# A change to a kernel

A Trainium2 kernel in raw Bass. Each change is traced through the code before it is run; then its result is given, and at the end why.

## The inputs

From the reference program:

~~~python
kernel_name = 'mk_seq_preln_d2_jaxref_r8_26b24a'
~~~

The reference program's inputs, by name, type and shape:

~~~text
L0_attn_x: float32 [2, 1024, 128]
L0_attn_ln_scale: float32 [128]
L0_attn_ln_bias: float32 [128]
L0_attn_Wq: float32 [128, 1024]
L0_attn_Wkv: float32 [128, 512]
L0_attn_qn_scale: float32 [64]
L0_attn_qn_bias: float32 [64]
L0_attn_kn_scale: float32 [64]
L0_attn_kn_bias: float32 [64]
L0_attn_Wout: float32 [1024, 128]
L0_ffn_W1: float32 [8, 128, 512]
L0_ffn_b1: float32 [8, 512]
L0_ffn_W2: float32 [8, 512, 128]
L0_ffn_b2: float32 [8, 128]
L0_ffn_Wr: float32 [128, 8]
L0_ffn_br: float32 [8]
L0_ffn_gamma: float32 [128]
L0_ffn_beta: float32 [128]
L1_attn_key_in: float32 [256, 4, 128]
L1_attn_value_in: float32 [256, 4, 128]
L1_attn_ln_g: float32 [128]
L1_attn_ln_b: float32 [128]
L1_attn_Wu: float32 [256, 128]
L1_attn_bu: float32 [256]
L1_attn_Wv: float32 [256, 128]
L1_attn_bv: float32 [256]
L1_attn_Wb: float32 [128, 128]
L1_attn_bb: float32 [128]
L1_attn_qqw: float32 [128]
L1_attn_qqb: float32 [128]
L1_attn_qkw: float32 [128]
L1_attn_qkb: float32 [128]
L1_attn_lqw: float32 [128]
L1_attn_lqb: float32 [128]
L1_attn_lkw: float32 [128]
L1_attn_lkb: float32 [128]
L1_attn_Wo: float32 [128, 256]
L1_attn_bo: float32 [128]
L1_attn_w_rel: float32 [127]
L1_ffn_w_gate: int32 [384, 128]
L1_ffn_w_up: int32 [384, 128]
L1_ffn_w_down: int32 [128, 384]
~~~

## The kernel

This version passes the check below. Parts that the changes do not touch are left out, as marked.

~~~python
from contextlib import ExitStack
import numpy as np
import concourse.bass as bass
from concourse import mybir
F32 = mybir.dt.float32
F32R = mybir.dt.float32r
I32 = mybir.dt.int32
U32 = mybir.dt.uint32
ALU = mybir.AluOpType
ACT = mybir.ActivationFunctionType
AX_X = mybir.AxisListType.X
P = 128
BATCH, SEQ, DIM = 2, 1024, 128
TILES = SEQ // P
HEADS, GROUPS, DH = 16, 4, 64
INNER, KV = HEADS * DH, GROUPS * DH
NORMED = HEADS + GROUPS
QKV = INNER + 2 * KV
EXPERTS, HID, TOP = 8, 512, 2
FT = HID // P
EH, S = 256, 128
UVB = 2 * EH + S
CHUNK = 64
HID1 = 384
HT = HID1 // P
SCALE1 = 1.0 / 127.0
LN_EPS, ATT_EPS = 1e-5, 1e-6
TURNED = HEADS // 2 + GROUPS
UNITS = 4
BLOCKS = HEADS // 2 * TILES // 2
BODY = 4
BODIES = BLOCKS // BODY
QB = 2 * P
KR = DH + UNITS
LATE = 4
FIRST = 1
T = 4
CW = T * P
CHUNKS = BATCH * TILES // T
PAIRED = [0, 2, 1, 3]
LNS = 4 * CHUNKS
W_UVB, W_O, W_GATE, W_UP, W_DOWN, W_TILES = 0, 5, 7, 10, 13, 16
def column(v):
    return v.rearrange("(p a) -> p a", a=1)
def row(v):
    return v.rearrange("(a n) -> a n", a=1)
def everywhere(v, parts=P):
    return v.partition_broadcast(parts)
def over_last(t, n):
    return t.unsqueeze(2).broadcast_to([t.shape[0], t.shape[1], n])
def over_mid(t, m):
    return t.unsqueeze(1).broadcast_to([t.shape[0], m, t.shape[1]])
def build(nc, a, turn, out):
    with ExitStack() as ctx:
        def sb(name, shape, dt=F32, where=ctx):
            return where.enter_context(nc.sbuf_tensor(name, shape, dt))
        def sem(name):
            return ctx.enter_context(nc.semaphore(name))
        psum = ctx.enter_context(nc.psum_tensor("psum", [P, 4096], F32))
# ... lines 60 to 78 left out
def first_layer(nc, a, xv, x, ident, wt, psum, sb, sem, c):
    with ExitStack() as own:
        def mine(name, shape, dt=F32):
            return sb(name, shape, dt, own)
# ... lines 83 to 93 left out
        kh = mine("kh", [P, GROUPS, SEQ], F32R)
        kl = mine("kl", [P, GROUPS, SEQ], F32R)
        vb = mine("vb", [P, GROUPS, TILES, DH])
        qs = [mine(f"qs{i}", [P, UNITS, P], F32R) for i in range(BODY)]
        qm = [mine(f"qm{i}", [P, UNITS, P], F32R) for i in range(BODY)]
        kg = mine("kg", [P, SEQ], F32R)
        kgl = mine("kgl", [P, SEQ], F32R)
        vg = mine("vg", [P, TILES, DH])
        PT = TILES * 2 * QB
        space = mine("space", [P, 12 * SEQ])
# ... lines 104 to 106 left out
        ot = [work[:, (4 + i) * QB:(5 + i) * QB] for i in range(2)]
        rinv = work[:, 6 * QB:7 * QB]
        late = work[:, 7 * QB:9 * QB]
        xkeep = space[:, 11 * SEQ:]
        nmx = mine("nmx", [P, UNITS])
        raw = space[:, 7 * SEQ:9 * SEQ]
        rawi = space[:, 9 * SEQ:9 * SEQ + (W_TILES - W_GATE) * P].bitcast(I32)
        at = 0
        spaces = []
        for size in (NORMED * DH, SEQ, TURNED * P, TURNED * P, TURNED * P, NORMED * DH, NORMED * DH):
            spaces.append(space[:, at:at + size])
            at += size
        hsq = spaces[0]
        xnt = spaces[1]
        qn = spaces[2][:, 0:INNER].rearrange("p (h d) -> p h d", d=DH)
        kn = spaces[2][:, INNER:].rearrange("p (g t d) -> p g t d", t=2, d=DH)
        t1 = [t.rearrange("p (h q) -> p h q", q=P) for t in spaces[3:5]]
        qk_raw = spaces[5:7]
        cen = [space[:, (3 + i) * SEQ:(4 + i) * SEQ].rearrange("p (j d) -> p j d", d=DIM) for i in range(BATCH)]
        sq = [space[:, (5 + i) * SEQ:(6 + i) * SEQ] for i in range(BATCH)]
        x_in = [sem(f"x_in{b}") for b in range(BATCH)]
        w_in = sem("w_in")
        c_in = sem("c_in")
        shared_in = sem("shared_in")
        r_in = sem("r_in")
        ident_made = sem("ident_made")
        w_float = sem("w_float")
        w_turned = sem("w_turned")
        w_kept = sem("w_kept")
        dve_step = sem("dve_step")
        act_step = sem("act_step")
        pool_step = sem("pool_step")
        cen_made = sem("cen_made")
        sq_made = sem("sq_made")
        var_made = sem("var_made")
        root_made = sem("root_made")
        xn_made = sem("xn_made")
        xn_turned = sem("xn_turned")
        xnt_made = sem("xnt_made")
        w_centred = sem("w_centred")
        qkv_made = sem("qkv_made")
        hsq_made = sem("hsq_made")
        hvar_made = sem("hvar_made")
        hroot_made = sem("hroot_made")
        hsum = sem("hsum")
        raw_made = sem("raw_made")
        keep_made = sem("keep_made")
        kn_made = sem("kn_made")
        qn_made = sem("qn_made")
        v_made = sem("v_made")
        twin_made = sem("twin_made")
        qn_turned = sem("qn_turned")
        t1_keys_made = sem("t1_keys_made")
        t1_made = sem("t1_made")
        keys_high_made = sem("keys_high_made")
        high_made = sem("high_made")
        low_made = sem("low_made")
        keys_low_made = sem("keys_low_made")
        q_in = [sem(f"q_in{i}") for i in range(BODY)]
        k_in = [sem(f"k_in{i}") for i in range(4)]
        v_in = [sem(f"v_in{i}") for i in range(4)]
        scored = sem("scored")
        max_made = sem("max_made")
        max_turned = sem("max_turned")
        max_placed = sem("max_placed")
        key_scored = sem("key_scored")
        exp_made = sem("exp_made")
        pool_added = sem("pool_added")
        late_added = sem("late_added")
        pv_made = sem("pv_made")
        sums_made = sem("sums_made")
        rinv_made = sem("rinv_made")
        ot_made = sem("ot_made")
        y_made = sem("y_made")
        x_added = sem("x_added")
        small = [(c["gamma"][:, :], everywhere(a["L0_ffn_gamma"])), (c["beta"][:, :], everywhere(a["L0_ffn_beta"])),
                 (c["wr"][:, :], a["L0_ffn_Wr"]), (c["br"][:, :], row(a["L0_ffn_br"])),
                 (c["lng"][:, :], column(a["L1_attn_ln_g"])), (c["lnb"][:, :], column(a["L1_attn_ln_b"])),
                 (c["bo"][:, :], everywhere(a["L1_attn_bo"])),
                 (c["rel"][:, 0:1], everywhere(a["L1_attn_w_rel"][CHUNK - 1:CHUNK])),
                 (c["rel"][:, 1:2], everywhere(a["L1_attn_w_rel"][CHUNK - 2:CHUNK - 1])),
                 (c["rel"][:, 2:3], everywhere(a["L1_attn_w_rel"][CHUNK - 1:CHUNK]))]
        biases = [a["L1_attn_bu"][0:P], a["L1_attn_bu"][P:EH], a["L1_attn_bv"][0:P], a["L1_attn_bv"][P:EH], a["L1_attn_bb"]]
        small += [(c["uvb_bias"][:, e:e + 1], column(v)) for e, v in enumerate(biases)]
        small += [(c["qk_cols"][:, n:n + 1], column(a[f"L1_attn_{v}"])) for n, v in enumerate(("qqw", "qkw", "qqb", "qkb"))]
        mine_small = [(aln_s[:, :], column(a["L0_attn_ln_scale"])), (aln_b[:, :], column(a["L0_attn_ln_bias"])),
                      (wout[:, :, :], a["L0_attn_Wout"].rearrange("(h p) d -> p h d", p=P))]
        for half in range(2):
            rows = slice(half * DH, (half + 1) * DH)
            mine_small += [(qk_s[rows, 0:1], column(a["L0_attn_qn_scale"])), (qk_s[rows, 1:2], column(a["L0_attn_kn_scale"])),
                           (qk_o[rows, 0:1], column(a["L0_attn_qn_bias"])), (qk_o[rows, 1:2], column(a["L0_attn_kn_bias"]))]
        N_RAW, N_SMALL = 7, len(mine_small)
        scores = [psum[:, SEQ * i:SEQ * (i + 1)] for i in range(2)]
        key_scores = [psum[:, 2 * SEQ + 512 * i:2 * SEQ + 512 * (i + 1)] for i in range(2)]
        outp = [psum[:, 3 * SEQ + 512 * i:3 * SEQ + 512 * (i + 1)] for i in range(2)]
        qkv = psum[:, 0:QKV]
        qnt = psum[:, QKV:QKV + TURNED * P]
        def exists(beta, part, back):
            return {"first": beta >= back, "mid": True, "last": beta < back}[part]
        block = own.enter_context(nc.Block())
        @block.sync
        def _(sp):
            sp.dma_start(x[:, 0], xv[0]).then_inc(x_in[0], 16)
            sp.dma_start(x[:, 1], xv[1]).then_inc(x_in[1], 16)
            for dst, src in mine_small:
                sp.dma_start(dst, src).then_inc(c_in, 16)
            sp.dma_start(wqkv[:, 0:INNER], a["L0_attn_Wq"]).then_inc(w_in, 16)
            sp.dma_start(wqkv[:, INNER:QKV], a["L0_attn_Wkv"]).then_inc(w_in, 16)
            for dst, src in small:
                sp.dma_start(dst, src).then_inc(shared_in, 16)
            with sp.Fori(0, BATCH) as b:
                def load_q(i, beta, wait=True):
                    n = BODY * i + beta
                    to = beta % BODY
                    if wait:
                        sp.wait_ge(key_scored, (b * BLOCKS + n - BODY + 1) * TILES)
                    at = bass.ds(n * QB, QB)
                    for h in range(2):
                        rows, cols = slice(h * DH, (h + 1) * DH), slice(2 * h, 2 * h + 2)
                        high = qh[rows, :, :].bitcast(F32).rearrange("p h q -> p (h q)")[:, at]
                        low = ql[rows, :, :].bitcast(F32).rearrange("p h q -> p (h q)")[:, at]
                        for dst, src in ((qs[to][0:DH, cols, :], high), (qs[to][DH:P, cols, :], low), (qm[to][0:DH, cols, :], high)):
                            sp.dma_start(dst.rearrange("p u q -> p (u q)").bitcast(F32), src).then_inc(q_in[to], 16)
                def load_k(i, quarter, wait=True):
                    if wait:
                        sp.wait_ge(key_scored, (b * BLOCKS + BODY * i - 1) * TILES + 2 * quarter + 2)
                    at = slice(quarter * QB, (quarter + 1) * QB)
                    sp.dma_start(kg[:, at].bitcast(F32), kh[:, :, at].bitcast(F32)[:, bass.ds(i // 2, 1), :].rearrange("p g k -> p (g k)")).then_inc(k_in[quarter], 16)
                    sp.dma_start(kgl[0:KR, at].bitcast(F32), kl[0:KR, :, at].bitcast(F32)[:, bass.ds(i // 2, 1), :].rearrange("p g k -> p (g k)")).then_inc(k_in[quarter], 16)
                def load_v(i, quarter, wait=True):
                    if wait:
                        sp.wait_ge(pv_made, (b * BLOCKS + BODY * i - 1) * TILES + 2 * quarter + 2)
                    at = slice(2 * quarter, 2 * quarter + 2)
                    sp.dma_start(vg[:, at, :], vb[:, i // 2, at, :]).then_inc(v_in[quarter], 16)
                def body(i, last):
                    load_q(i, 2)
                    for quarter in range(4):
                        load_k(i, quarter)
                        if quarter:
                            load_v(i, quarter - 1)
                    load_q(i, 3)
                    load_v(i, 3)
                    if not last:
                        load_q(i, 4)
                        load_q(i, 5)
                for t in range(4):
                    for made in (keys_low_made, v_made):
                        sp.wait_ge(made, TILES * b + 2 * t + 2)
                    load_k(0, t, wait=False)
                    load_v(0, t, wait=False)
                    for made in (high_made, low_made):
                        sp.wait_ge(made, TILES * b + 2 * t + 2)
                    load_q(0, t, wait=False)
                load_q(0, 4)
                load_q(0, 5)
                with sp.Fori(1, BODIES - 1) as i:
                    body(i, last=False)
                body(BODIES - 1, last=True)
        @block.gpsimd
        def _(pool):
            pool.memset(ident[:, :], 0.0).then_inc(pool_step, 1)
            pool.memset(c["ones_square"][:, :], 1.0).then_inc(pool_step, 1)
            pool.wait_ge(pool_step, 1)
            pool.affine_select(out=ident[:, :], in_=ident[:, :], compare_op=ALU.not_equal, fill=1.0, base=0,
                               pattern=[[-1, P]], channel_multiplier=1).then_inc(ident_made, 1)
            with pool.Fori(0, BATCH) as b:
                def high(j):
                    at = slice(j * P, (j + 1) * P)
                    pool.wait_ge(t1_keys_made, TILES * b + j + 1)
                    pool.sem_inc(pool_step, 1)
                    pool.tensor_scalar(kh[:, :, at], t1[j % 2][:, HEADS // 2:, :], 1.0, 0.0, ALU.mult, ALU.add)\
                        .then_inc(keys_high_made, 1)
                    pool.wait_ge(keys_high_made, TILES * b + j + 1)
                    pool.tensor_tensor(kl[0:DH, :, at], t1[j % 2][0:DH, HEADS // 2:, :], kh[0:DH, :, at].bitcast(F32),
                                       ALU.subtract).then_inc(keys_low_made, 1)
                    pool.wait_ge(t1_made, TILES * b + j + 1)
                    pool.sem_inc(pool_step, 1)
                    pool.tensor_scalar(qh[:, :, at], t1[j % 2][:, 0:HEADS // 2, :], 1.0, 0.0, ALU.mult, ALU.add)\
                        .then_inc(high_made, 1)
                for j in range(TILES):
                    pool.wait_ge(kn_made, TILES * b + j + 1)
                    pool.sem_inc(pool_step, 1)
                    pool.tensor_scalar(kn[:, :, 1, :], kn[:, :, 0, :], 1.0, 0.0, ALU.mult, ALU.add).then_inc(twin_made, 1)
                    if j:
                        high(j - 1)
                high(TILES - 1)
                def slot(i, beta, part):
                    if not exists(beta, part, 1):
                        return
                    m = b * BLOCKS + BODY * i + beta - 1
                    par = (beta - 1) % 2
                    for kt in range(1, TILES if part != "last" else LATE):
                        pool.wait_ge(exp_made, m * TILES + kt + 1)
                        if kt == 1:
                            if exists(beta, part, 3):
                                pool.wait_ge(sums_made, m - 1)
                        else:
                            pool.wait_ge(pool_added, m * (TILES - 1) + kt - 1)
                        pool.tensor_tensor(acc[par], pt[par][:, 0, :] if kt == 1 else acc[par], pt[par][:, kt, :], ALU.add)\
                            .then_inc(pool_added, 1)
                for beta in range(BODY):
                    slot(0, beta, "first")
                with pool.Fori(1, BODIES) as i:
                    for beta in range(BODY):
                        slot(i, beta, "mid")
                slot(BODIES, 0, "last")
        @block.tensor
        def _(pe):
            pe.wait_ge(ident_made, 1)
            for b in range(BATCH):
                pe.wait_ge(xn_made, b + 1)
                for j in range(TILES):
                    last = pe.transpose(psum[:, b * SEQ + j * P:b * SEQ + (j + 1) * P], cen[b][:, j, :], ident[:, :])
                last.then_inc(xn_turned, 1)
            pe.wait_ge(r_in, 16 * N_RAW)
            pe.wait_ge(w_float, 1)
            for t in range(W_TILES):
                last = pe.transpose(psum[:, 2 * SEQ + t * P:2 * SEQ + (t + 1) * P], raw[:, t * P:(t + 1) * P], ident[:, :])
            last.then_inc(w_turned, 1)
            pe.wait_ge(w_kept, 1)
            pe.wait_ge(w_centred, 1)
            pe.wait_ge(keep_made, 1)
            with pe.Fori(0, BATCH) as b:
                def project(j):
                    if j:
                        pe.wait_ge(raw_made, TILES * b + j)
                        pe.wait_ge(v_made, TILES * b + j)
                    for n in range(QKV // 512):
                        last = pe.matmul(qkv[:, n * 512:(n + 1) * 512], xnt[:, j * P:(j + 1) * P],
                                         wqkv[:, n * 512:(n + 1) * 512], start=True, stop=True)
                    last.then_inc(qkv_made, 1)
                pe.wait_ge(xnt_made, b + 1)
                project(0)
                project(1)
                pe.wait_ge(x_added, FIRST + b * BLOCKS)
                for j in range(TILES):
                    if j + 2 < TILES:
                        project(j + 2)
                    pe.wait_ge(qn_made, TILES * b + j + 1)
                    if j:
                        pe.wait_ge(t1_made, TILES * b + j)
                    pe.wait_ge(twin_made, TILES * b + j + 1)
                    for h in range(TURNED):
                        last = pe.transpose(qnt[:, h * P:(h + 1) * P], spaces[2][:, h * P:(h + 1) * P], ident[:, :])
                    last.then_inc(qn_turned, 1)
                pe.wait_ge(t1_made, TILES * b + TILES)
                pe.wait_ge(keys_high_made, TILES * b + TILES)
                def unit_scores(i, beta, part, u):
                    n = b * BLOCKS + BODY * i + beta
                    if u == 0:
                        pe.wait_ge(q_in[beta], 96 * (b * BODIES + i + 1))
                        if not (part == "first" and beta == 0):
                            pe.wait_ge(max_placed, n)
                    if not (part == "first" and beta == 0 and u < 2):
                        pe.wait_ge(max_made, n * UNITS + u - 1)
                    for half in range(2):
                        cols = slice(half * 512, half * 512 + 512)
                        last = pe.matmul(scores[u % 2][:, cols], qs[beta][:, u, :], kh[:, i // 2, cols], start=True, stop=True)
                    last.then_inc(scored, 1)
                def tile_scores(i, beta, part, kt):
                    m, to = b * BLOCKS + BODY * i + beta - 1, (beta - 1) % BODY
                    if kt == 0:
                        pe.wait_ge(max_placed, m + 1)
                    if kt % 2 == 0:
                        pe.wait_ge(k_in[kt // 2], 32 * (b * BODIES + (i if beta else i - 1) + 1))
                    if not (part == "first" and beta == 1 and kt < 2):
                        pe.wait_ge(exp_made, m * TILES + kt - 1)
                    keys = slice(kt * P, (kt + 1) * P)
                    pe.matmul(key_scores[kt % 2], kg[:, keys], qs[to][:, :, :].rearrange("p u q -> p (u q)"), start=True, stop=False)
                    pe.matmul(key_scores[kt % 2], kgl[0:KR, keys], qm[to][0:KR, :, :].rearrange("p u q -> p (u q)"),
                              start=False, stop=True).then_inc(key_scored, 1)
                def tile_values(i, beta, part, back, kt):
                    m, par = b * BLOCKS + BODY * i + beta - back, (beta - back) % 2
                    if not exists(beta, part, 1) or (part == "first" and beta == 1):
                        pe.wait_ge(exp_made, m * TILES + kt + 1)
                    if kt % 2 == 0:
                        pe.wait_ge(v_in[kt // 2], 16 * (b * BODIES + (i if beta >= back else i - 1) + 1))
                    if kt == 0 and exists(beta, part, 3):
                        pe.wait_ge(x_added, FIRST + m - 1)
                    for h in range(2):
                        last = pe.matmul(outp[par][h * DH:(h + 1) * DH, 0:QB], vg[:, kt, :], pt[par][:, kt, h * QB:(h + 1) * QB],
                                         start=(kt == 0), stop=(kt == TILES - 1))
                    last.then_inc(pv_made, 1)
                def sums(i, beta, part):
                    m, par = b * BLOCKS + BODY * i + beta - 2, (beta - 2) % 2
                    pe.wait_ge(pool_added, (m + 1) * (TILES - 1))
                    terms = [acc[par]] + ([late] if part == "last" and beta == 1 else [])
                    for k, term in enumerate(terms):
                        for h in range(2):
                            last = pe.matmul(outp[par][h * DH:(h + 1) * DH, QB:2 * QB], c["ones_square"][:, 0:DH],
                                             term[:, h * QB:(h + 1) * QB], start=(k == 0), stop=(k == len(terms) - 1))
                    last.then_inc(sums_made, 1)
                def turn_maxima(i, beta):
                    pe.wait_ge(max_made, (b * BLOCKS + BODY * i + beta + 1) * UNITS)
                    pe.matmul(scores[0][DH:KR, 0:P], nmx[:, :], ident[:, :], start=True, stop=True).then_inc(max_turned, 1)
                def project_out(i, beta):
                    m, par = b * BLOCKS + BODY * i + beta - 2, (beta - 2) % 2
                    pe.wait_ge(ot_made, m + 1)
                    for t in range(2):
                        last = pe.matmul(outp[par][:, QB + t * P:QB + (t + 1) * P], ot[par][:, t * P:(t + 1) * P],
                                         wout[:, (i if beta >= 2 else i - 1), :], start=True, stop=True)
                    last.then_inc(y_made, 1)
                def slot(i, beta, part):
                    for pair in range(TILES // 2):
                        both = (2 * pair, 2 * pair + 1)
                        if part != "last" and pair < UNITS // 2:
                            for u in both:
                                unit_scores(i, beta, part, u)
                        if exists(beta, part, 1):
                            for kt in both:
                                tile_scores(i, beta, part, kt)
                        back = 1 if pair else 2
                        if exists(beta, part, back):
                            for kt in both:
                                tile_values(i, beta, part, back, (kt - 2) % TILES)
                        if pair == 1 and exists(beta, part, 2):
                            sums(i, beta, part)
                        if pair == 2 and part != "last":
                            turn_maxima(i, beta)
                        if pair == 3 and exists(beta, part, 2):
                            project_out(i, beta)
                for beta in range(BODY):
                    slot(0, beta, "first")
                with pe.Fori(1, BODIES) as i:
                    for beta in range(BODY):
                        slot(i, beta, "mid")
                for beta in range(2):
                    slot(BODIES, beta, "last")
        @block.scalar
        def _(act):
            act.dma_start(raw[:, 0:2 * P].rearrange("p (t d) -> p t d", t=2), a["L1_attn_Wu"].rearrange("(t p) d -> p t d", p=P)).then_inc(r_in, 16)
            act.dma_start(raw[:, 2 * P:4 * P].rearrange("p (t d) -> p t d", t=2), a["L1_attn_Wv"].rearrange("(t p) d -> p t d", p=P)).then_inc(r_in, 16)
            act.dma_start(raw[:, 4 * P:5 * P], a["L1_attn_Wb"]).then_inc(r_in, 16)
            act.dma_start(raw[:, W_O * P:W_GATE * P], a["L1_attn_Wo"]).then_inc(r_in, 16)
            act.dma_start(rawi[:, 0:HID1].rearrange("p (t d) -> p t d", t=HT), a["L1_ffn_w_gate"].rearrange("(t p) d -> p t d", p=P)).then_inc(r_in, 16)
            act.dma_start(rawi[:, HID1:2 * HID1].rearrange("p (t d) -> p t d", t=HT), a["L1_ffn_w_up"].rearrange("(t p) d -> p t d", p=P)).then_inc(r_in, 16)
            act.dma_start(rawi[:, 2 * HID1:3 * HID1], a["L1_ffn_w_down"]).then_inc(r_in, 16)
            for b in range(BATCH):
                act.wait_ge(cen_made, b + 1)
                act.activation(sq[b], cen[b].rearrange("p j d -> p (j d)"), ACT.Square).then_inc(sq_made, 1)
            for b in range(BATCH):
                act.wait_ge(var_made, b + 1)
                act.activation(st[:, b, 2, :], st[:, b, 1, :], ACT.Sqrt).then_inc(root_made, 1)
            act.wait_ge(c_in, 16 * N_SMALL)
            for b in range(BATCH):
                act.wait_ge(xn_turned, b + 1)
                act.activation((xnt, xkeep)[b], psum[:, b * SEQ:(b + 1) * SEQ], ACT.Identity, bias=aln_b[:, 0:1], scale=aln_s[:, 0:1])\
                   .then_inc((xnt_made, keep_made)[b], 1)
            act.wait_ge(w_turned, 1)
            act.activation(wt[:, 0:SEQ], psum[:, 2 * SEQ:3 * SEQ], ACT.Copy)
            act.activation(wt[:, SEQ:2 * SEQ], psum[:, 3 * SEQ:4 * SEQ], ACT.Copy).then_inc(w_kept, 1)
            with act.Fori(0, BATCH) as b:
                def scale(j):
                    act.wait_ge(qn_turned, TILES * b + j + 1)
                    if j >= 2:
                        act.wait_ge(high_made, TILES * b + j - 1)
                        act.wait_ge(low_made, TILES * b + j - 1)
                        act.wait_ge(keys_low_made, TILES * b + j - 1)
                    act.activation(t1[j % 2][:, HEADS // 2:, :].rearrange("p h q -> p (h q)"), qnt[:, HEADS // 2 * P:], ACT.Identity,
                                   bias=qk_o[:, 1:2], scale=qk_s[:, 1:2]).then_inc(t1_keys_made, 1)
                    act.activation(t1[j % 2][:, 0:HEADS // 2, :].rearrange("p h q -> p (h q)"), qnt[:, 0:HEADS // 2 * P], ACT.Identity,
                                   bias=qk_o[:, 0:1], scale=qk_s[:, 0:1]).then_inc(t1_made, 1)
                def out_of_psum(j):
                    act.wait_ge(qkv_made, TILES * b + j + 1)
                    if j >= 2:
                        act.wait_ge(qn_made, TILES * b + j - 1)
                    act.activation(qk_raw[j % 2], qkv[:, 0:NORMED * DH], ACT.Copy).then_inc(raw_made, 1)
                    act.activation(vb[:, :, j, :], qkv[:, NORMED * DH:QKV].rearrange("p (g d) -> p g d", d=DH), ACT.Copy).then_inc(v_made, 1)
                out_of_psum(0)
                for j in range(TILES):
                    act.wait_ge(raw_made, TILES * b + j + 1)
                    act.activation(hsq, qk_raw[j % 2], ACT.Square).then_inc(hsq_made, 1)
                    if j + 1 < TILES:
                        out_of_psum(j + 1)
                    act.wait_ge(hvar_made, TILES * b + j + 1)
                    act.activation(hst[:, 2, :], hst[:, 1, :], ACT.Sqrt).then_inc(hroot_made, 1)
                    if j:
                        scale(j - 1)
                scale(TILES - 1)
                def slot(i, beta, part):
                    if not exists(beta, part, 1):
                        return
                    m = b * BLOCKS + BODY * i + beta - 1
                    par = (beta - 1) % 2
                    for kt in range(TILES):
                        act.wait_ge(key_scored, m * TILES + kt + 1)
                        if exists(beta, part, 3):
                            if kt == 0:
                                act.wait_ge(pool_added, (m - 1) * (TILES - 1))
                            act.wait_ge(pv_made, (m - 2) * TILES + kt + 1)
                        act.activation(pt[par][:, kt, :], key_scores[kt % 2], ACT.Exp).then_inc(exp_made, 1)
                for beta in range(BODY):
                    slot(0, beta, "first")
                with act.Fori(1, BODIES) as i:
                    for beta in range(BODY):
                        slot(i, beta, "mid")
                slot(BODIES, 0, "last")
        @block.vector
        def _(dve):
            dve.memset(kl[DH:KR, :, :].bitcast(F32), 1.0)
            dve.sem_inc(x_added, FIRST)
            steps = 0
            for b in range(BATCH):
                xb = x[:, b, :, :]
                dve.wait_ge(x_in[b], 16)
                dve.tensor_reduce(st[:, b, 0, :], xb, AX_X, ALU.add).then_inc(dve_step, 1)
                dve.wait_ge(dve_step, steps + 1)
                dve.tensor_scalar(st[:, b, 0, :], st[:, b, 0, :], 1.0 / DIM, None, ALU.mult).then_inc(dve_step, 1)
                dve.wait_ge(dve_step, steps + 2)
                dve.tensor_tensor(cen[b], xb, over_last(st[:, b, 0, :], DIM), ALU.subtract).then_inc(cen_made, 1)
                steps += 2
            for b in range(BATCH):
                dve.wait_ge(sq_made, b + 1)
                dve.tensor_reduce(st[:, b, 1, :], sq[b].rearrange("p (j d) -> p j d", d=DIM), AX_X, ALU.add).then_inc(dve_step, 1)
                steps += 1
                dve.wait_ge(dve_step, steps)
                dve.tensor_scalar(st[:, b, 1, :], st[:, b, 1, :], (1.0 + ATT_EPS) / DIM, ATT_EPS * LN_EPS, ALU.mult, ALU.add).then_inc(var_made, 1)
            for b in range(BATCH):
                dve.wait_ge(root_made, b + 1)
                dve.reciprocal(st[:, b, 3, :], st[:, b, 2, :]).then_inc(dve_step, 1)
                steps += 1
                dve.wait_ge(dve_step, steps)
                dve.tensor_tensor(cen[b], cen[b], over_last(st[:, b, 3, :], DIM), ALU.mult).then_inc(xn_made, 1)
            dve.wait_ge(r_in, 16 * N_RAW)
            dve.tensor_scalar(raw[:, W_GATE * P:], rawi[:, :], SCALE1, None, ALU.mult).then_inc(w_float, 1)
            dve.wait_ge(w_in, 32)
            heads = wqkv[:, 0:NORMED * DH].rearrange("p (h d) -> p h d", d=DH)
            dve.tensor_reduce(wmean[:, :], heads, AX_X, ALU.add).then_inc(dve_step, 1)
            dve.wait_ge(dve_step, steps + 1)
            dve.tensor_scalar(wmean[:, :], wmean[:, :], 1.0 / DH, None, ALU.mult).then_inc(dve_step, 1)
            dve.wait_ge(dve_step, steps + 2)
            dve.tensor_tensor(heads, heads, over_last(wmean[:, :], DH), ALU.subtract).then_inc(w_centred, 1)
            dve.wait_ge(c_in, 16 * N_SMALL)
            dve.tensor_scalar(qk_s[:, 0:1], qk_s[:, 0:1], DH ** -0.5, None, ALU.mult).then_inc(dve_step, 1)
            dve.tensor_scalar(qk_o[:, 0:1], qk_o[:, 0:1], DH ** -0.5, None, ALU.mult).then_inc(dve_step, 1)
            dve.wait_ge(shared_in, 16 * len(small))
            dve.wait_ge(keep_made, 1)
            with dve.Fori(0, BATCH) as b:
                def low(j):
                    dve.wait_ge(high_made, TILES * b + j + 1)
                    dve.tensor_tensor(ql[:, :, j * P:(j + 1) * P], t1[j % 2][:, 0:HEADS // 2, :],
                                      qh[:, :, j * P:(j + 1) * P].bitcast(F32), ALU.subtract).then_inc(low_made, 1)
                for j in range(TILES):
                    n = TILES * b + j
                    dve.wait_ge(hsq_made, n + 1)
                    dve.tensor_reduce(hst[:, 0, :], hsq.rearrange("p (h d) -> p h d", d=DH), AX_X, ALU.add)\
                       .then_inc(hsum, 1)
                    dve.wait_ge(hsum, 2 * n + 1)
                    dve.tensor_scalar(hst[:, 1, :], hst[:, 0, :], 1.0 / DH, ATT_EPS, ALU.mult, ALU.add).then_inc(hvar_made, 1)
                    dve.wait_ge(hroot_made, n + 1)
                    dve.reciprocal(hst[:, 3, :], hst[:, 2, :]).then_inc(hsum, 1)
                    dve.wait_ge(hsum, 2 * n + 2)
                    if j:
                        dve.wait_ge(qn_turned, n)
                    dve.wait_ge(raw_made, n + 1)
                    heads_raw = qk_raw[j % 2].rearrange("p (h d) -> p h d", d=DH)
                    dve.tensor_tensor(kn[:, :, 0, :], heads_raw[:, HEADS:, :], over_last(hst[:, 3, HEADS:], DH), ALU.mult).then_inc(kn_made, 1)
                    dve.tensor_tensor(qn, heads_raw[:, 0:HEADS, :], over_last(hst[:, 3, 0:HEADS], DH), ALU.mult).then_inc(qn_made, 1)
                    if j >= 2:
                        low(j - 2)
                low(TILES - 2)
                def slot(i, beta, part):
                    n = b * BLOCKS + BODY * i + beta
                    def add(m, par):
                        dve.wait_ge(y_made, m + 1)
                        dve.wait_ge(x_added, FIRST + m)
                        c_at = (beta - 3) % BODY
                        at = x[:, b, 2 * c_at:2 * c_at + 2, :]
                        dve.tensor_tensor(at, at, outp[par][:, QB:2 * QB].rearrange("p (t d) -> p t d", d=DIM), ALU.add)\
                           .then_inc(x_added, 1)
                    if part != "last":
                        for u in range(UNITS):
                            dve.wait_ge(scored, n * UNITS + u + 1)
                            if u == 0 and not (part == "first" and beta == 0):
                                dve.wait_ge(max_turned, n)
                            dve.tensor_reduce(nmx[:, u:u + 1], scores[u % 2], AX_X, ALU.max, negate=True).then_inc(max_made, 1)
                            if u == 1 and exists(beta, part, 3):
                                add(n - 3, (beta - 3) % 2)
                    elif exists(beta, part, 3):
                        add(n - 3, (beta - 3) % 2)
                    if exists(beta, part, 2):
                        m, par = n - 2, (beta - 2) % 2
                        dve.wait_ge(sums_made, m + 1)
                        dve.reciprocal(rinv, outp[par][:, QB:2 * QB]).then_inc(rinv_made, 1)
                    if exists(beta, part, 2):
                        m, par = n - 2, (beta - 2) % 2
                        dve.wait_ge(rinv_made, m + 1)
                        dve.wait_ge(pv_made, (m + 1) * TILES)
                        if exists(beta, part, 4):
                            dve.wait_ge(y_made, m - 1)
                        dve.tensor_tensor(ot[par], outp[par][:, 0:QB], rinv, ALU.mult).then_inc(ot_made, 1)
                    if part != "last":
                        dve.wait_ge(max_turned, n + 1)
                        dve.tensor_tensor(qm[beta][DH:KR, :, :], over_mid(scores[0][DH:KR, 0:P], UNITS),
                                          over_last(ident[DH:KR, DH:KR], P), ALU.mult).then_inc(max_placed, 1)
                slot(0, 0, "first")
                low(TILES - 1)
                for beta in range(1, BODY):
                    slot(0, beta, "first")
                with dve.Fori(1, BODIES) as i:
                    for beta in range(BODY):
                        slot(i, beta, "mid")
                slot(BODIES, 0, "last")
                dve.tensor_copy(xnt, xkeep).then_inc(xnt_made, 1)
                m = (b + 1) * BLOCKS - 1
                tiles = pt[(BLOCKS - 1) % 2]
                for kt in range(LATE + 1, TILES):
                    dve.wait_ge(exp_made, m * TILES + kt + 1)
                    if kt > LATE + 1:
                        dve.wait_ge(late_added, b * (TILES - LATE - 2) + kt - LATE - 1)
                    if kt == TILES - 1:
                        dve.wait_ge(pool_added, m * (TILES - 1) + LATE - 1)
                    dve.tensor_tensor(late, tiles[:, LATE, :] if kt == LATE + 1 else late, tiles[:, kt, :], ALU.add)\
                       .then_inc(*((late_added, 1) if kt < TILES - 1 else (pool_added, TILES - LATE)))
                for beta in (1, 2):
                    slot(BODIES, beta, "last")
def rest(nc, a, x, ident, wt, psum, sb, sem, out, c, turn):
    gamma, beta, bo, ones, br, wr = c["gamma"], c["beta"], c["bo"], c["ones_square"], c["br"], c["wr"]
    with ExitStack() as own:
        def mine(name, shape, dt=F32):
            return sb(name, shape, dt, own)
        stats = mine("stats", [P, LNS, T, 6])
        mv = mine("mv", [P, LNS, T, 2])
        inv = mine("inv", [P, LNS, 2, T])
        minus = mine("minus", [P, CHUNKS, T])
        half_power = mine("half_power", [P, 2 * T])
        y0 = mine("y0", [P, CHUNKS, T, DIM])
        yb = mine("yb", [P, T, DIM])
        xb = mine("xb", [P, CHUNKS, T, DIM])
        turned = mine("turned_rows", [P, CHUNKS, CW])
        ysum = mine("ysum", [P, CHUNKS])
        turn_q = mine("turn_q", [P, S])
        router = mine("router", [1, BATCH, 8, EXPERTS])
        chosen = mine("chosen", [1, BATCH, EXPERTS], U32)
        wv = mine("wv", [1, BATCH, 4])
        wb = mine("wb", [P, BATCH, TOP])
        w1s = mine("w1s", [P, BATCH, TOP, HID])
        w2s = mine("w2s", [P, BATCH, TOP, FT, DIM])
        b1s = mine("b1s", [P, BATCH, TOP, FT])
        b2s = mine("b2s", [1, BATCH, TOP, DIM])
        b2w = mine("b2w", [1, BATCH, 2, DIM])
        hid = [mine(f"hid{i}", [P, TOP * FT, CW]) for i in range(2)]
        uvb = mine("uvb", [P, CHUNKS, UVB // P, CW])
        heads = mine("heads", [P, BATCH, 2, CW])
        prod = mine("prod", [P, 3, CW])
        kern = mine("kern", [P, 3, CW])
        vu = mine("vu", [P, 3, 2, CW])
        mix = mine("mix", [P, BATCH, 2, CW])
        gate = [hid[i][:, 0:HT, :] for i in range(2)]
        hid1 = [hid[i][:, HT:2 * HT, :] for i in range(2)]
        step = sem("step")
        pool_step = sem("pool_step2")
        var_made = sem("var2_made")
        inv_made = sem("inv_made")
        rows_made = sem("rows_made")
        rows_turned = sem("rows_turned")
        rows_kept = sem("rows_kept")
        logits_made = sem("logits_made")
        shifted = sem("shifted")
        exp_made = sem("exp2_made")
        chosen_made = sem("chosen_made")
        wv_made = sem("wv_made")
        wb_spread = sem("wb_spread")
        exp_w = sem("exp_w")
        up_in = [sem(f"up_in{b}") for b in range(BATCH)]
# ... lines 672 to 701 left out
        UP = TOP * FT
        IN = UVB // P
        def batch_half(ch):
            return ch // 2, ch % 2
        def xc(ch):
            b, h = batch_half(ch)
            return x[:, b, T * h:T * (h + 1), :]
        def wide(m):
            return psum[:, (m % 4) * CW:(m % 4 + 1) * CW]
        def by_token(m):
            return psum[:, (4 + m % 2) * CW:(5 + m % 2) * CW]
        def other(m):
            return psum[:, (6 + m % 2) * CW:(7 + m % 2) * CW]
        FIRST_IN = CHUNKS * UP
        FIRST_PAIR = FIRST_IN + CHUNKS * IN
        def wait_wide(pe, m):
            m -= 4
            if m < 0:
                return
            if m < FIRST_IN:
                pe.wait_ge(gelu_made, m + 1)
            elif m < FIRST_PAIR:
                pe.wait_ge(silu_made, m - FIRST_IN + 1)
            else:
                pe.wait_ge(up_taken, (m - FIRST_PAIR) // 2 + 1)
        def wait_by_token(pe, m):
            if m >= 2:
                pe.wait_ge(token_out, m - 1)
        OTHER = ([("rows", n) for n in range(8)]
# ... lines 731 to 733 left out
        def wait_other(pe, m):
            if m < 2:
                return
            kind, n = OTHER[m - 2]
            if kind == "rows":
                pe.wait_ge(rows_kept, n + 1)
            elif kind == "turned_q":
                pe.wait_ge(prod_made, 3 * (n // 4) + 3)
            else:
                pe.wait_ge(relu_made, 3 * (n // 4) + n % 4)
        block = own.enter_context(nc.Block())
        @block.sync
        def _(sp):
            sp.dma_start(turn_q[:, :], turn).then_inc(turn_in, 16)
            for b in range(BATCH):
                sp.wait_ge(chosen_made, b + 1)
                es = [sp.value_load(chosen[0:1, b, k:k + 1], min_val=0, max_val=EXPERTS - 1) for k in range(TOP)]
                for k, e in enumerate(es):
                    sp.dma_start(w1s[:, b, k, :], a["L0_ffn_W1"][bass.ds(e, 1), :, :].rearrange("e d f -> d (e f)")).then_inc(up_in[b], 16)
                for k, e in enumerate(es):
                    sp.dma_start(b1s[:, b, k, :], a["L0_ffn_b1"][bass.ds(e, 1), :].rearrange("e (t f) -> f (e t)", f=P), allow_slow_non_contiguous=True).then_inc(b1_in[b], 16)
                for k, e in enumerate(es):
                    sp.dma_start(w2s[:, b, k, :, :], a["L0_ffn_W2"][bass.ds(e, 1), :, :].rearrange("e (t f) d -> f (e t) d", f=P)).then_inc(down_in[b], 16)
                    sp.dma_start(b2s[:, b, k, :], a["L0_ffn_b2"][bass.ds(e, 1), :]).then_inc(down_in[b], 16)
            for n, ch in enumerate(PAIRED):
                b, h = batch_half(ch)
                sp.wait_ge(x_final, n + 1)
                sp.dma_start(out[b].rearrange("(p j) d -> p j d", j=TILES)[:, T * h:T * (h + 1), :], xc(ch)).then_inc(stored, 16)
            sp.wait_ge(stored, 16 * CHUNKS)
        @block.gpsimd
        def _(pool):
            pool.memset(half_power[:, :], -0.5).then_inc(pool_step, 1)
            pool.wait_ge(pool_step, 1)
            roots = [0]
            def root(k, both=False):
                roots[0] += 1
                pool.wait_ge(var_made, roots[0])
                flat = inv[:, k, 0:2 if both else 1, :].rearrange("p s t -> p (s t)")
                pool.tensor_tensor(flat, flat, half_power[:, 0:2 * T if both else T], ALU.pow).then_inc(inv_made, 1)
            def shortcut(ch):
                b, h = batch_half(ch)
                k = 2 * CHUNKS + ch
                pool.wait_ge(rows_made, CHUNKS + ch + 1)
                pool.tensor_tensor(minus[:, ch, :], mv[:, k, :, 0], inv[:, k, 0, :], ALU.mult).then_inc(pool_step, 1)
                pool.tensor_tensor(xb[:, ch, :, :], xc(ch), over_mid(bo[:, :], T), ALU.add).then_inc(pool_step, 1)
                pool.wait_ge(pool_step, 1 + 4 * ch + 2)
                pool.tensor_scalar(minus[:, ch, :], minus[:, ch, :], -1.0, 0.0, ALU.mult, ALU.add).then_inc(pool_step, 1)
                pool.wait_ge(pool_step, 1 + 4 * ch + 3)
                for t in range(T):
                    last = pool.tensor_scalar(yb[:, t, :], xc(ch)[:, t, :], inv[:, k, 0, t:t + 1], minus[:, ch, t:t + 1], ALU.mult, ALU.add)
                last.then_inc(pool_step, 1)
                pool.wait_ge(pool_step, 1 + 4 * ch + 4)
                pool.tensor_tensor(xb[:, ch, :, :], xb[:, ch, :, :], yb[:, :, :], ALU.add).then_inc(short_made, 1)
            def products(h):
                pool.wait_ge(silu_made, (3 + h) * IN)
                if h:
                    pool.wait_ge(mix_made, 1)
                for n, (l, m) in ((1, (1, 0)), (2, (1, 1))):
                    last = pool.tensor_tensor(vu[:, n, :, :], uvb[:, 2 * m + h, 2:4, :], uvb[:, 2 * l + h, 0:2, :], ALU.mult)
                last.then_inc(vu_made, 1)
            for k in range(CHUNKS):
                root(k)
            for ch in range(CHUNKS):
                pool.tensor_tensor(xb[:, ch, :, :], xc(ch), over_mid(beta[:, :], T), ALU.add).then_inc(beta_added, 1)
            for ch in range(CHUNKS):
                root(CHUNKS + ch)
                root(2 * CHUNKS + ch, both=True)
                shortcut(ch)
            products(0)
            products(1)
            root(3 * CHUNKS)
            root(3 * CHUNKS + 1)
            root(3 * CHUNKS + 2)
            root(3 * CHUNKS + 3)
# ... lines 808 to 810 left out
            def next_other():
                wait_other(pe, others[0])
                others[0] += 1
                return other(others[0] - 1)
            def turn(n, ch):
                pe.wait_ge(rows_made, n + 1)
                at = next_other()
                for t in range(T):
                    last = pe.transpose(at[:, t * P:(t + 1) * P], y0[:, ch, t, :], ident[:, :])
                last.then_inc(rows_turned, 1)
            def ffn_up(ch):
                b = ch // 2
                if ch % 2 == 0:
                    pe.wait_ge(up_in[b], 16 * TOP)
                for n in range(UP):
                    m = ch * UP + n
                    wait_wide(pe, m)
                    pe.matmul(wide(m), w1s[:, b, n // FT, (n % FT) * P:(n % FT + 1) * P], turned[:, ch, :],
                              start=True, stop=True).then_inc(hid_made, 1)
# ... lines 830 to 840 left out
            def gau_in(n, ch):
                pe.wait_ge(rows_kept, CHUNKS + n + 1)
                for e in range(IN):
                    m = FIRST_IN + n * IN + e
                    wait_wide(pe, m)
                    pe.matmul(wide(m), wt[:, e * P:(e + 1) * P], turned[:, ch, :], start=True, stop=True).then_inc(uvb_made, 1)
            def turn_position(h):
                pe.wait_ge(heads_made, h + 1)
                pe.wait_ge(turn_in, 16)
                pe.matmul(next_other(), turn_q[:, :], heads[:, 1, 0, :], start=True, stop=True).then_inc(turned_q, 1)
            def gau_dots(h):
                for n in (0, 2, 1):
                    pe.wait_ge(prod_made, 3 * h + {0: 1, 2: 2, 1: 3}[n])
                    pe.matmul(next_other(), c["ones_square"][:, :], prod[:, n, :], start=True, stop=True).then_inc(dots_made, 1)
            def gau_out(h):
                for l in range(BATCH):
                    wait_by_token(pe, CHUNKS + 2 * h + l)
                    pe.wait_ge(mix_made, h + 1)
                    for t in range(T):
                        for e in range(2):
                            last = pe.matmul(by_token(CHUNKS + 2 * h + l)[:, t * P:(t + 1) * P], mix[:, l, e, t * P:(t + 1) * P],
                                             wt[:, (W_O + e) * P:(W_O + e + 1) * P], start=(e == 0), stop=(e == 1))
                    last.then_inc(gau_made, 1)
            def gate_up(n):
                pe.wait_ge(rows_kept, 2 * CHUNKS + n + 1)
                for k in range(HT):
                    for s, w in enumerate((W_GATE, W_UP)):
                        m = FIRST_PAIR + 2 * (n * HT + k) + s
                        wait_wide(pe, m)
                        last = pe.matmul(wide(m), wt[:, (w + k) * P:(w + k + 1) * P], turned[:, PAIRED[n], :], start=True, stop=True)
                    last.then_inc(pair_made, 1)
# ... lines 872 to 882 left out
            def logits(b):
                pe.wait_ge(rows_kept, 2 * b + 2)
                for h in range(2):
                    last = pe.matmul(by_token(b)[0:1, 0:EXPERTS], ysum[:, 2 * b + h:2 * b + h + 1], wr[:, :], start=(h == 0), stop=(h == 1))
                last.then_inc(logits_made, 1)
            def spread(b):
                pe.wait_ge(wv_made, b + 1)
                pe.matmul(by_token(b)[:, P:P + TOP], ones[0:1, :], wv[:, b, 0:TOP], start=True, stop=True).then_inc(wb_spread, 1)
# ... lines 891 to 938 left out
            def keep(n, ch, scale=None, bias=None, total=None):
                act.wait_ge(rows_turned, n + 1)
                at = other(OTHER.index(("rows", n)))
                if scale is None:
                    act.activation(turned[:, ch, :], at, ACT.Copy, **({} if total is None else dict(accum_out=total))).then_inc(rows_kept, 1)
                else:
                    act.activation(turned[:, ch, :], at, ACT.Identity, bias=bias, scale=scale).then_inc(rows_kept, 1)
# ... lines 946 to 955 left out
            def silu(n, ch):
                for e in range(IN):
                    act.wait_ge(uvb_made, n * IN + e + 1)
                    act.activation(uvb[:, ch, e, :], wide(FIRST_IN + n * IN + e), ACT.Silu, bias=c["uvb_bias"][:, e:e + 1])\
                       .then_inc(silu_made, 1)
            def relus(h):
                for i, n in enumerate((0, 2, 1)):
                    act.wait_ge(dots_made, 3 * h + i + 1)
                    if h and i == 0:
                        act.wait_ge(mix_made, 1)
                    act.activation(kern[:, n, :], other(OTHER.index(("dots", 4 * h + i + 1))), ACT.Relu, bias=c["rel"][:, n:n + 1],
                                   scale=1.0 / CHUNK).then_inc(relu_made, 1)
                act.wait_ge(relu_made, 3 * (h + 1))
                act.activation(kern[:, :, :], kern[:, :, :], ACT.Square).then_inc(kern_made, 1)
            def gates(n):
                for k in range(HT):
                    act.wait_ge(pair_made, n * HT + k + 1)
                    if n >= 2:
                        act.wait_ge(up_taken, (n - 2) * HT + k + 1)
                    act.activation(gate[n % 2][:, k, :], wide(FIRST_PAIR + 2 * (n * HT + k)), ACT.Silu).then_inc(gate_made, 1)
# ... lines 976 to 1005 left out
            def link(ins):
                steps[0] += 1
                ins.then_inc(step, 1)
                dve.wait_ge(step, steps[0])
# ... lines 1010 to 1020 left out
            def normalise(k, rows, ch, which=0):
                dve.wait_ge(inv_made, k + 1)
                for t in range(T):
                    last = dve.tensor_scalar(y0[:, ch, t, :], rows[:, t, :], mv[:, k, t, 0:1], inv[:, k, which, t:t + 1], ALU.subtract, ALU.mult)
                last.then_inc(rows_made, 1)
# ... lines 1026 to 1076 left out
            def gau_heads(h):
                dve.wait_ge(silu_made, (3 + h) * IN)
                if h:
                    dve.wait_ge(dots_made, 3)
                for l, n in ((1, 0), (0, 1), (0, 0), (1, 1)):
                    last = dve.tensor_scalar(heads[:, l, n, :], uvb[:, 2 * l + h, IN - 1, :], c["qk_cols"][:, n:n + 1],
                                             c["qk_cols"][:, 2 + n:3 + n], ALU.mult, ALU.add)
                last.then_inc(heads_made, 1)
            def gau_same(h):
                dve.wait_ge(heads_made, h + 1)
                dve.tensor_tensor(prod[:, 0, :], heads[:, 0, 0, :], heads[:, 0, 1, :], ALU.mult).then_inc(prod_made, 1)
                dve.tensor_tensor(prod[:, 2, :], heads[:, 1, 0, :], heads[:, 1, 1, :], ALU.mult).then_inc(prod_made, 1)
            def gau_cross(h):
                dve.wait_ge(turned_q, h + 1)
                dve.tensor_tensor(prod[:, 1, :], other(OTHER.index(("turned_q", 4 * h))), heads[:, 0, 1, :], ALU.mult).then_inc(prod_made, 1)
                link(dve.tensor_tensor(vu[:, 0, :, :], uvb[:, h, 2:4, :], uvb[:, h, 0:2, :], ALU.mult))
# ... lines 1093 to 1104 left out
            def add_gau(n):
                ch = PAIRED[n]
                dve.wait_ge(gau_made, n + 1)
                dve.wait_ge(short_made, ch + 1)
                dve.tensor_tensor(xc(ch), by_token(n).rearrange("p (t d) -> p t d", d=DIM), xb[:, ch, :, :], ALU.add).then_inc(token_out, 1)
                dve.wait_ge(token_out, CHUNKS + n + 1)
                moments(3 * CHUNKS + n, xc(ch), LN_EPS)
            def last_rows(n):
                normalise(3 * CHUNKS + n, xc(PAIRED[n]), PAIRED[n])
            def gate_times_up(n, k):
                dve.wait_ge(gate_made, n * HT + k + 1)
                if k == 0 and n >= 2:
                    dve.wait_ge(down_made, n - 1)
                dve.tensor_tensor(hid1[n % 2][:, k, :], wide(FIRST_PAIR + 2 * (n * HT + k) + 1), gate[n % 2][:, k, :], ALU.mult)\
                   .then_inc(up_taken, 1)
            def after_gates(n):
                for k in range(HT):
                    gate_times_up(n, k)
            def final(n):
                dve.wait_ge(down_made, n + 1)
                dve.tensor_tensor(xc(PAIRED[n]), by_token(n).rearrange("p (t d) -> p t d", d=DIM), xc(PAIRED[n]), ALU.add)\
                   .then_inc(x_final, 1)
# ... lines 1127 to 1171 left out
_OUTS = [((BATCH, SEQ, DIM), "float32")]
def turn_of_position_1():
    half = S // 2
    angle = np.float32(10000.0) ** (-np.arange(half, dtype=np.float32) / np.float32(half))
    cos, sin = np.cos(angle), np.sin(angle)
    turn = np.zeros((S, S), np.float32)
    at = np.arange(half)
    turn[at, at] = turn[at + half, at + half] = cos
    turn[at, at + half] = -sin
    turn[at + half, at] = sin
    return np.ascontiguousarray(turn.T)
def kernel(**inputs):
# ... lines 1184 to 1187 left out
    for name, value in inputs.items():
        v = np.ascontiguousarray(value)
        arrays[f"in_{name}"] = v
        args[name] = nc.dram_tensor(f"in_{name}", v.shape, mybir.dt.from_np(v.dtype), kind="ExternalInput").ap()
    arrays["turn"] = turn_of_position_1()
    turn = nc.dram_tensor("turn", (S, S), F32, kind="ExternalInput").ap()
    shape, dtype = _OUTS[0]
    out = nc.dram_tensor("out_0", shape, mybir.dt.from_np(np.dtype(dtype)), kind="ExternalOutput").ap()
# ... lines 1196 to 1199 left out
~~~

## The check

Each version is built for the chip and then run in the instruction-level simulator with its race detector on. The run must end, and the outputs must be finite and agree with the reference within bounds. A version can fail by a data race, a semaphore race, a deadlock, NaN or inf, wrong values, a read of memory that it has not written, or a refusal by the build. The simulator fills memory that was never written with NaN and refuses most reads of bytes that still belong to an earlier tile.

## Change 1, to the kernel above

~~~diff
--- before.py
+++ after.py
@@ -269,6 +269,9 @@
             pool.wait_ge(pool_step, 1)
             pool.affine_select(out=ident[:, :], in_=ident[:, :], compare_op=ALU.not_equal, fill=1.0, base=0,
                                pattern=[[-1, P]], channel_multiplier=1).then_inc(ident_made, 1)
+            pool.wait_ge(ident_made, 1)
+            pool.memset(kl[DH:KR, :, :].bitcast(F32), 1.0).then_inc(pool_step, 1)
+            pool.wait_ge(pool_step, 3)
             with pool.Fori(0, BATCH) as b:
                 def high(j):
                     at = slice(j * P, (j + 1) * P)
@@ -323,7 +326,6 @@
             for t in range(W_TILES):
                 last = pe.transpose(psum[:, 2 * SEQ + t * P:2 * SEQ + (t + 1) * P], raw[:, t * P:(t + 1) * P], ident[:, :])
             last.then_inc(w_turned, 1)
-            pe.wait_ge(w_kept, 1)
             pe.wait_ge(w_centred, 1)
             pe.wait_ge(keep_made, 1)
             with pe.Fori(0, BATCH) as b:
@@ -338,6 +340,7 @@
                 pe.wait_ge(xnt_made, b + 1)
                 project(0)
                 project(1)
+                pe.wait_ge(w_kept, 1)
                 pe.wait_ge(x_added, FIRST + b * BLOCKS)
                 for j in range(TILES):
                     if j + 2 < TILES:
@@ -503,7 +506,6 @@
                 slot(BODIES, 0, "last")
         @block.vector
         def _(dve):
-            dve.memset(kl[DH:KR, :, :].bitcast(F32), 1.0)
             dve.sem_inc(x_added, FIRST)
             steps = 0
             for b in range(BATCH):
~~~

### Trace

1. The diff, hunk by hunk.
 - Hunk 1: Pool gains a wait on `ident_made`, a memset of `kl[DH:KR, :, :]` (partitions 64 to 67, 4096 fp32 each) incrementing `pool_step`, and a wait for `pool_step` 3.
 - Hunk 2: the tensor queue loses `pe.wait_ge(w_kept, 1)` before the batch loop.
 - Hunk 3: that wait returns inside the loop, after `project(0)` and `project(1)`.
 - Hunk 4: the vector queue loses its memset of the same `kl` rows. `dve.sem_inc(x_added, FIRST)` stays.

2. Can the count 3 on `pool_step` be reached early? Before the new wait, the increments are one from the `ident` memset, one from `ones_square` and one from the `kl` memset. The `pool.sem_inc(pool_step, 1)` lines stand later, inside the loop on the same queue. The maximum at that point is exactly 3, so passing means that all three memsets finished. The older wait for 1 gains no candidate increment, because the new memset issues only after it and after `ident_made`. `ident_made` rises once, from `affine_select`, whose issue depends only on `pool_step` 1. No cycle arises.

3. Is the new operand legal on Pool? It is SBUF, 4-byte, starts at partition 64, and dim 0 selects partitions. The fp32 bitcast is the one the removed vector line used. Nothing here touches PSUM, which the Trainium skill's GPSIMD page forbids to this engine. No allocation changes.

4. Who reads `kl` rows 64 to 67? Only `load_k`, through `kl[0:KR, :, at]`. Its first trip runs at b=0, t=0 after `sp.wait_ge(made, TILES * b + 2 * t + 2)`, thus `keys_low_made` at 2. Those increments come from Pool's `tensor_tensor(kl[0:DH, ...])` in `high(0)` and `high(1)`, both after the wait for 3. The GPSIMD page warns that consecutive Pool instructions are no barrier between cores. Here the completion of the memset is waited for on its semaphore, so the warning is met. A middle load, t=2, needs 6, and the last needs 8; at b=1 they need 10 to 16. All inherit the same order.

5. Does another write meet those rows? The Pool subtraction writes `kl[0:DH]`, partitions 0 to 63. Rows 64 to 67 have one writer, once, and both batches reuse the ones. `kgl[0:KR]` receives rows that are all written.

6. Did the removed vector memset carry an order? It had no increment. `sem_inc(x_added, FIRST)` still gives 1, so `pe.wait_ge(x_added, FIRST + b * BLOCKS)` passes at b=0, and at b=1 needs 1+32 as before. The next vector operation is a reduce guarded by `x_in[0]`; it reads nothing of `kl`.

7. What can the early projections now overlap? `QKV` is 1536, so `project` writes columns 0 to 1535, banks 0 to 2. The copies that raise `w_kept` read columns 2048 to 4095, banks 4 to 7. The PSUM page raises a collision only for a shared bank and quadrant, and these share none. Banks 0 to 3 were also read by ACT for `xnt` and `xkeep`; `xnt_made` 1 and `keep_made` 1 remain waited for before `project(0)`.

8. When are banks 4 and 5 first overwritten? `qnt` spans columns 1536 to 3071, banks 3 to 5, written by the transposes at j=0. The moved `w_kept` wait precedes that loop. Moreover `project(1)` needs `raw_made` 1, which ACT raises after both copies on its strict FIFO. The suspicion has no gap left.

9. Could `raw` be overwritten sooner? `raw` covers 7168 to 9215 and `qk_raw` covers 6912 to 9471. ACT writes `qk_raw[0]` only after its own `act.wait_ge(w_turned, 1)`, which confirms PE's reads. `wqkv` is final through `w_centred`, still waited for. `xnt` occupies 1280 to 2303, apart from the buffer that the first `hsq` fills.

10. Does the moved wait stall? ACT reaches `w_kept` after `w_turned`, which PE raises before the loop; neither needs a projection. `out_of_psum(0)` follows and finds `qkv_made` 1. At b=1, `w_kept` still stands at 1, with no clear printed, so the wait passes again. The `qkv_made` counts, 1 to 8 and then 9 to 16, are unaltered.

11. No fault survives. The riskiest new access is the sync DMA reading rows 64 to 67 written by Pool; `pool.wait_ge(pool_step, 3)` ahead of the `keys_low_made` increments closes it. The early projections are closed by disjoint banks and by the `w_kept` wait before `qnt`. The forecast is a pass.

Verdict before the run: it passes the check (chance of passing: 95 in 100).

### Result

The version passed the check.

## Why change 1 passed

A near version failed with a data race:

~~~text
RaceCondition: Serialization hazard (Pool instruction with Q7 core 4 writing SBUF partitions 64-79 then Pool instruction with Q7 core 0 writing SBUF partitions 64-79): the earlier instruction is Pool instruction #8 and engine Pool is only synchronized with Pool instructions through #5 when the current instruction issues; two Q7 cores both reading, or both writing, the same 16 SBUF partitions at the same time can corrupt data and hang the Pool engine (seen on trn2 hardware). Make the Pool engine wait for the earlier instruction's completion before it issues the current one.
Earlier instruction:
[cut]
~~~

From that version to this one:

~~~diff
--- before.py
+++ after.py
@@ -270,5 +270,7 @@
             pool.affine_select(out=ident[:, :], in_=ident[:, :], compare_op=ALU.not_equal, fill=1.0, base=0,
                                pattern=[[-1, P]], channel_multiplier=1).then_inc(ident_made, 1)
-            pool.memset(kl[DH:KR, :, :].bitcast(F32), 1.0)
+            pool.wait_ge(ident_made, 1)
+            pool.memset(kl[DH:KR, :, :].bitcast(F32), 1.0).then_inc(pool_step, 1)
+            pool.wait_ge(pool_step, 3)
             with pool.Fori(0, BATCH) as b:
                 def high(j):
~~~

The riskiest place is the moved memset, `pool.memset(kl[DH:KR, :, :].bitcast(F32), 1.0)`. It starts at partition 64, so its Q7 core 0 writes partitions there. Pool instructions that start at partition 0, such as `affine_select` on `ident[:, :]`, use core 4 for partitions 64 to 79.

The near version had no wait between the two. Its message reports core 4, then core 0, writing 64-79, with Pool synchronized only through #5. The earlier instruction is likely `affine_select`, since the message text is cut. The rule is from the message: the Pool engine must wait for the earlier instruction's completion before issuing the current one.

`pool.wait_ge(ident_made, 1)` now supplies that. The reverse change, from start 64 back to start-0 work in the loop, is closed by the memset's increment and `pool.wait_ge(pool_step, 3)`. No run isolates that second wait.

The DMA readers are also safe: `load_k` waits for `keys_low_made`, raised only after that wait. The moved `w_kept` wait is harmless because `project` writes columns 0 to 1535, while the `wt` copies read 2048 to 4095, and it still precedes the `qnt` transposes.

On a chip. No chip run of this version is shown, and a pass in the simulator leaves that open.

The trace in hindsight. The outcome was right, but the hazard shown by the near run was not traced. Step 2 correctly counts 3 on `pool_step`, and step 4 correctly shows that the `kl` ones precede the DMA reads. Step 4 cites the warning about consecutive Pool instructions only for data order. Neither step asks which core writes partitions 64 to 79 in the memset and in its start-0 neighbours. Step 2 treats `pool.wait_ge(ident_made, 1)` only for the count and as cycle-free, though it separates the blamed writes. Step 11 therefore ranks the DMA read as riskiest without weighing the core overlap. The recounted column ranges, banks and semaphore values agree with the code. The pass supports the PSUM and `w_kept` reasoning in the simulator only. No step rested on left-out lines.

To carry over. When a Pool instruction starting at a nonzero partition is placed among start-0 Pool instructions, map Q7 cores from each operand's start and check for a completion wait on both sides wherever two cores touch the same 16 partitions, even in unrelated buffers.
